# A change to a kernel

A Trainium2 kernel in raw Bass. Each change is traced through the code before it is run; then its result is given, and at the end why.

## The inputs

From the reference program:

~~~python
kernel_name = 'mk_adaln_d1_jaxref_r8_ce9e51'
~~~

The reference program's inputs, by name, type and shape:

~~~text
L0_attn_x: float32 [8, 512, 128]
L0_attn_W_in: float32 [256, 128]
L0_attn_W_state: float32 [128, 128]
L0_attn_W_dt: float32 [128, 128]
L0_attn_b_dt: float32 [128]
L0_attn_A_log: float32 [128]
L0_attn_W_C: float32 [128, 128]
L0_attn_D: float32 [128]
L0_attn_W_out: float32 [128, 128]
L0_ffn_Wq: float32 [128, 128]
L0_ffn_bq: float32 [128]
L0_ffn_Wk: float32 [128, 128]
L0_ffn_bk: float32 [128]
L0_ffn_Wv: float32 [128, 128]
L0_ffn_bv: float32 [128]
L0_ffn_Wo: float32 [128, 128]
L0_ffn_bo: float32 [128]
L0_ffn_Wg: float32 [128, 8]
L0_ffn_bg: float32 [8]
L0_ffn_W1: float32 [8, 128, 512]
L0_ffn_b1: float32 [8, 512]
L0_ffn_W2: float32 [8, 512, 128]
L0_ffn_b2: float32 [8, 128]
L0_ffn_g1: float32 [128]
L0_ffn_be1: float32 [128]
L0_ffn_g2: float32 [128]
L0_ffn_be2: float32 [128]
L0_c: float32 [8, 128]
L0_wmod: float32 [128, 768]
~~~

## The kernel

This version passes the check below. Parts that the changes do not touch are left out, as marked.

~~~python
from contextlib import ExitStack
import concourse.bass as bass
from concourse import mybir
ALU = mybir.AluOpType
ACT = mybir.ActivationFunctionType
AX = mybir.AxisListType
F32 = mybir.dt.float32
F32R = mybir.dt.float32r
I32 = mybir.dt.int32
P = 128
LN_EPS = 1e-5
RATE_EPS = 1e-4
DT_MAX = 10.0
DT_CLAMP = 20.0
MIN_GATE = 0.25
BANK = 512
SMAX_BANKS = 3
PV_AT = 1
STACK_STEP = 2
class Queue:
    def __init__(self, sem):
        self.sem, self.count, self.steps, self.met = sem, 0, [], {}
    def wait(self, *marks):
        for sem, value in marks:
            if self.met.get(sem.name, 0) < value:
                self.met[sem.name] = value
                self.steps.append(lambda e, s=sem, v=value: e.wait_ge(s, v))
    def do(self, instruction, after=(), signal=True):
        self.wait(*after)
        if not signal:
            self.steps.append(instruction)
            return None
        self.count += 1
        self.steps.append(lambda e: instruction(e).then_inc(self.sem, 1))
        return (self.sem, self.count)
    def dma(self, stream, out, in_, after=()):
        self.wait(*after)
        stream.count += 16
        self.steps.append(lambda e: e.dma_start(out, in_).then_inc(stream.sem, 16))
        return (stream.sem, stream.count)
    def play(self, engine):
        for step in self.steps:
            step(engine)
class Stream:
    def __init__(self, sem):
        self.sem, self.count = sem, 0
class Slot:
    def __init__(self, ap):
        self.ap, self.marks, self.held = ap, (), False
    @property
    def free(self):
        return self.marks
    @free.setter
    def free(self, marks):
        self.marks, self.held = tuple(marks), False
class Ring:
    def __init__(self, slots):
        self.slots, self.n = slots, 0
    def ready(self):
        return not all(slot.held for slot in self.slots)
    def take(self):
        assert self.ready(), "all slots taken"
        while self.slots[self.n % len(self.slots)].held:
            self.n += 1
        slot = self.slots[self.n % len(self.slots)]
        self.n += 1
        slot.held = True
        return slot
    def get(self):
        while not self.ready():
            yield
        return self.take()
class Region:
    def __init__(self, nc, start):
        self.nc, self.at = nc, start
    def place(self, name, shape, dtype=F32):
        size = 4
        for n in shape[1:]:
            size *= n
        start = (self.at + 31) // 32 * 32
        self.at = start + size
        assert self.at <= self.nc.sbuf_usable_end, (name, self.at)
        return self.nc.alloc_sbuf_tensor_at(name, shape, dtype, offset=start)
def pause(steps):
    for _ in range(steps):
        yield
def chained(parts):
    for part in parts:
        yield from part
def run_beside(parts, at_once):
    running, parts = [], list(parts)
    while parts or running:
        if parts and len(running) < at_once:
            running.append(parts.pop(0))
        for part in list(running):
            if next(part, "ended") == "ended":
                running.remove(part)
def adaln_block(nc, a, out):
    B, L, D = a["x"].shape
    TB = L // P
    NT = B * TB
    H = 16
    HD = D // H
    G4 = 4
    E, _, FF = a["W1"].shape
    NF = FF // P
    K = 2
    SCORE_SCALE = float(HD) ** -0.5
    DEEP = 4
    LEAD = 24
    NUMBERS = 8
    GROUPS = ((0, B - 2), (B - 2, B))
    assert D == P and L == BANK and H == G4 * G4 and 3 * HD < 32
    tiles_of = [(K * L * (hi - lo) + E * (P - 1)) // P for lo, hi in GROUPS]
    x_tiles = a["x"].rearrange("b (i p) d -> b p i d", p=P)
    out_tiles = out.rearrange("b (i p) d -> b p i d", p=P)
    sorted_x = [nc.dram_tensor(f"sorted_x{n}", [t * P, D], F32).ap() for n, t in enumerate(tiles_of)]
    sorted_y = [nc.dram_tensor(f"sorted_y{n}", [t * P, D], F32).ap() for n, t in enumerate(tiles_of)]
    with ExitStack() as scope:
        sem = lambda name: scope.enter_context(nc.semaphore(name))
        pe, act, dve, pool, sp = (Queue(sem(n)) for n in ("pe_done", "act_done", "dve_done", "pool_done", "sp_done"))
        stream = lambda name: Stream(sem(name))
        s_first, s_ssm, s_consts = stream("first_in"), stream("ssm_weights_in"), stream("consts_in")
        s_zero, s_moe = stream("zeroed"), stream("moe_weights_in")
        s_ones = stream("ones_row_in")
        s_x = [stream(f"x_in_{b}") for b in range(B)]
        s_stack = [stream(f"stack_in_{n}") for n in range(2)]
        s_max = [stream(f"max_in_{n}") for n in range(4)]
        s_scatter = [stream(f"scattered_{n}") for n in range(2)]
        s_load = [stream(f"sorted_x_in_{n}") for n in range(4)]
        s_store = [stream(f"sorted_y_out_{n}") for n in range(4)]
        s_gather = [stream(f"gathered_{n}") for n in range(2)]
        s_out = [stream(f"out_stored_{n}") for n in range(2)]
        psum = scope.enter_context(nc.psum_tensor("psum", [P, 8, BANK], F32))
        banks = [Slot(psum[:, n, :]) for n in range(8)]
        keep = Region(nc, nc.sbuf_base)
        X = keep.place("X", [P, NT, D])
        ident = keep.place("ident", [P, P])
        rows = keep.place("rows", [P, B, 4, D])
        SB, CB, GG, GBE = range(4)
        vec_names = ["b_dt", "A_log", "Dskip", "bq", "bq_rot", "bk", "bk_rot", "bv"]
        vecs = keep.place("vecs_sb", [P, len(vec_names)])
        row_names = ["bo", "g1", "be1", "g2", "be2"]
        row_pack = keep.place("row_pack_sb", [P, len(row_names) * D + 2 * E])
        rowc = row_pack[:, 0:len(row_names) * D].rearrange("p (n d) -> p n d", d=D)
        bg_row = row_pack[:, len(row_names) * D:len(row_names) * D + E]
        pri_row = row_pack[:, len(row_names) * D + E:len(row_names) * D + 2 * E]
        W_Q, W_QR, W_K, W_KR, W_V, W_O = range(6)
        widths = [6 * D, L, L, P, E, E * NF]
        consts = keep.place("consts_sb", [P, sum(widths)])
        Wqkv, cos_t, sin_t, before, Wg, b1c = (consts[:, sum(widths[:n]):sum(widths[:n + 1])] for n in range(len(widths)))
# ... lines 152 to 167 left out
        QS, KS = [None, None], [None, None]
        KS[0] = keep.place("KS0", [P, G4, L], F32R)
        experts_at = keep.at
        QS[0] = keep.place("QS0", [P, H, L], F32R)
        late_at = keep.at
        KS[1] = keep.place("KS1", [P, G4, L], F32R)
        QS[1] = keep.place("QS1", [P, H, L], F32R)
        rest_at = keep.at
        ssm = Region(nc, rest_at)
        gate = ssm.place("gate", [P, B, L])
        Wssm = ssm.place("Wssm", [P, 6, D])
        W_INU, W_GATE, W_STATE, W_DT, W_C, W_OUT = range(6)
# ... lines 180 to 182 left out
        setup = Region(nc, ssm.at)
        ssm_work = [{n: ssm.place(f"{n}_{i}", [P, L]) for n in ("dt", "ed")} for i in range(DEEP)]
        first_pack = setup.place("first_pack_sb", [P, B + 6 * D])
        cT, wmod = first_pack[:, 0:B], first_pack[:, B:B + 6 * D].rearrange("c (n d) -> c n d", n=6)
        silu_c = setup.place("silu_c", [P, B])
        silu_cb = setup.place("silu_cb", [P, B, P])
        bv_b = setup.place("bv_b", [P, P])
        gates = setup.place("gates", [P, 2, B, D])
        gsign = setup.place("gsign", [P, 2, B, D])
        stats_a = setup.place("stats_a", [P, DEEP, TB, 6])
        mv_a = setup.place("mv_a", [P, DEEP, TB, 2])
        rstd_a = setup.place("rstd_a", [P, DEEP, TB])
        xn_a = setup.place("xn_a", [P, DEEP, TB, D])
        early_at = ssm.at
        early = Region(nc, early_at)
        vaug0 = early.place("vaug0", [P, TB, H, 32])
        h2T_slot = Slot(early.place("h2T", [P, L]))
        rope = [early.place(f"rope{i}", [P, L]) for i in range(2)]
        hi = early.place("hi", [P, L], F32R)
        lo = early.place("lo", [P, L], F32R)
        stats_b = early.place("stats_b", [P, 2, TB, 6])
        mv_b = early.place("mv_b", [P, 2, TB, 2])
        rstd_b = early.place("rstd_b", [P, 2, TB])
        constrow = early.place("constrow", [G4 * TB, 2, P])
        col = lambda name: vecs[:, vec_names.index(name):vec_names.index(name) + 1]
        row = lambda name: rowc[:, row_names.index(name), :]
        over_tiles = lambda ap: ap.unsqueeze(1).to_broadcast([P, TB, D])
        tiles = lambda t, b: t[:, b * TB:(b + 1) * TB, :]
        flat = lambda ap: ap.rearrange("p i d -> p (i d)")
        sp.dma(s_first, first_pack[:, :], a["first_pack"])
        first_in = act.dma(s_first, ident[:, :], a["ident"])
        x_in = [sp.dma(s_x[0], tiles(X, 0), x_tiles[0])]
        sp.dma(s_ssm, Wssm[:, :, :], a["ssm_pack"].rearrange("c (n d) -> c n d", d=D))
        sp.dma(s_ssm, vecs[:, :], a["vecs"])
        ssm_in = sp.dma(s_ssm, row_pack[:, :], a["row_pack"].partition_broadcast(P))
        x_in += [sp.dma(s_x[b], tiles(X, b), x_tiles[b]) for b in range(1, B)]
        sp.dma(s_consts, consts[:, :], a["consts"])
        consts_in = sp.dma(s_consts, tile_no[:, :], a["tile_no"][:, 0:max(tiles_of)])
        half_set = dve.do(lambda e: e.memset(half[:, :], -0.5))
        ones_set = dve.do(lambda e: e.memset(ones[:, :], 1.0))
        cleared = [{}, {}]
        def clear_stacks(i):
            for t in (QS[i], KS[i]):
                for j in range(0, t.shape[1], 4):
                    cleared[i] = pool.do(lambda e, t=t, j=j: e.memset(t[:, j:j + 4, :].bitcast(F32), 0.0))
                    yield
        for _ in clear_stacks(0):
            pass
        for n, t in enumerate(tiles_of):
            zeroed = sp.dma(s_zero, sorted_x[n].rearrange("(p r) d -> p (r d)", p=P),
                            QS[0][:, :, :].bitcast(F32).rearrange("p h t -> p (h t)")[:, 0:t * D], [cleared[0]])
        def chain(queue):
            last = [()]
            def step(instruction, after=()):
                mark = queue.do(instruction, [*last[0], *after])
                last[0] = (mark,)
                return mark
            return step
        def normalise(src, dst, stats, mv, rstd, after, free):
            for i in range(TB):
                seen = dve.do(lambda e, i=i: e.bn_stats(stats[:, i, :], src[:, i, :]), [*after, *free])
            for i in range(TB):
                summed = dve.do(lambda e, i=i: e.bn_aggr(mv[:, i, :], stats[:, i, :]), [seen])
            with_eps = pool.do(lambda e: e.tensor_scalar(rstd[:, :], mv[:, :, 1], LN_EPS, None, ALU.add), [summed])
            powered = pool.do(lambda e: e.tensor_tensor(rstd[:, :], rstd[:, :], half[:, :], ALU.pow), [with_eps, half_set])
            yield
            yield
            yield
            for i in range(TB):
                done = dve.do(lambda e, i=i: e.tensor_scalar(
                    dst[:, i, :], src[:, i, :], mv[:, i, 0:1], rstd[:, i:i + 1], ALU.subtract, ALU.mult), [powered])
            return done
        def transpose_tiles(src, bank, after):
            for i in range(TB):
                done = pe.do(lambda e, i=i: e.transpose(bank.ap[:, i * P:(i + 1) * P], src(i), ident[:, :]),
                             [*after, *bank.free], signal=i == TB - 1)
            return done
        def per_tile_product(bank, lhsT, rhs, after, width=D):
            for i in range(TB):
                done = pe.do(lambda e, i=i: e.matmul(bank.ap[:, i * width:(i + 1) * width], lhsT(i), rhs, start=True, stop=True),
                             [*after, *bank.free], signal=i == TB - 1)
            return done
# ... lines 265 to 267 left out
        mod_sa = dve.do(lambda e: e.tensor_copy(modc[:, 0, :], banks[0].ap[:, 0:B]), [mods])
        mod_ready = dve.do(lambda e: e.tensor_scalar(modc[:, 1, :], banks[0].ap[:, B:2 * B], 1.0, None, ALU.add), [mods])
        banks[0].free = (mod_sa, mod_ready)
        made_ready = {}
        def make_rows():
            for b in range(B):
                spread = dve.do(lambda e, b=b: e.tensor_scalar(silu_cb[:, b, :], ones[:, :], silu_c[:, b:b + 1], None, ALU.mult), [silued, ones_set])
            yield
            for b in range(B):
# ... lines 277 to 288 left out
            yield
            m = dve.do(lambda e: e.tensor_scalar(g, g, MIN_GATE, None, ALU.max), [m])
            yield
            m = dve.do(lambda e: e.scalar_tensor_tensor(out=g, in0=sgn, scalar=-1.0, in1=g, op0=ALU.add, op1=ALU.mult), [m])
            gates_ready = m
            yield
            made_ready["cb"] = pool.do(lambda e: e.tensor_scalar(rows[:, :, CB, :], rows[:, :, CB, :], 1.0, 1.0, ALU.add, ALU.mult), [sb_cb])
            over_rows = lambda ap: ap.unsqueeze(1).to_broadcast([P, B, D])
            made_ready["Wout"] = dve.do(lambda e: e.tensor_tensor(Wout_b[:, :, :], gates[:, 0, :, :], over_rows(Wssm[:, W_OUT, :]), ALU.mult), [gates_ready, ssm_in])
            yield
            gg = pool.do(lambda e: e.tensor_tensor(rows[:, :, GG, :], gates[:, 1, :, :], over_rows(row("g2")), ALU.mult), [gates_ready, ssm_in, gb_in])
            made_ready["gg"] = pool.do(lambda e: e.tensor_tensor(rows[:, :, GBE, :], gates[:, 1, :, :], over_rows(row("be2")), ALU.mult), [gg])
            fused_bank = banks[6]
            for n, wi in enumerate((W_STATE, W_DT)):
                fused = pe.do(lambda e, n=n, wi=wi: e.matmul(fused_bank.ap[:, n * D:(n + 1) * D], Wssm[:, W_INU, :], Wssm[:, wi, :], start=True, stop=True), [ssm_in, *fused_bank.free])
            made_ready["fused"] = dve.do(lambda e: e.tensor_copy(Wfused[:, :, :].rearrange("p n d -> p (n d)"), fused_bank.ap[:, 0:2 * D]), [fused])
            fused_bank.free = (made_ready["fused"],)
            m = dve.do(lambda e: e.scalar_tensor_tensor(out=rate3[:, 0:1], in0=col("A_log"), scalar=-1.0, in1=col("A_log"), op0=ALU.mult, op1=ALU.min), [ssm_in])
            made_ready["A"] = dve.do(lambda e: e.tensor_scalar(rate3[:, 1:2], col("A_log"), 0.0, None, ALU.max), [m])
            yield from clear_stacks(1)
            bv_spread = dve.do(lambda e: e.tensor_scalar(bv_b[:, :], ones[:, :], col("bv"), None, ALU.mult), [ssm_in, ones_set])
            row_bank = banks[7]
            bv_wo = pe.do(lambda e: e.matmul(row_bank.ap[:, 0:D], bv_b[:, :], Wqkv[:, W_O, :], start=True, stop=True), [bv_spread, consts_in, *row_bank.free])
            made_ready["attn_row"] = dve.do(lambda e: e.tensor_tensor(attn_row[:, :], row_bank.ap[:, 0:D], row("bo"), ALU.add), [bv_wo])
            row_bank.free = (made_ready["attn_row"],)
            yield
        hT_in, gated, x2_in = {}, {}, {}
        a_free = [() for _ in range(DEEP)]
        turn_banks, gate_banks = Ring(banks[0:3]), Ring(banks[3:6])
        def first_part(b):
            s = b % DEEP
            xn = xn_a[:, s]
            normed = yield from normalise(tiles(X, b), xn, stats_a[:, s], mv_a[:, s], rstd_a[:, s], [x_in[b]], a_free[s])
            yield
            bank = turn_banks.take()
            turned = transpose_tiles(lambda i: xn[:, i, :], bank, [normed, first_in])
            a_free[s] = (turned,)
            yield
# ... lines 327 to 334 left out
            out_bank.free = (gated[b],)
        run_beside([make_rows()] + [first_part(b) for b in range(B)], DEEP + 1)
        first_done = [(q.sem, q.count) for q in (pe, act, dve, pool)]
        act.steps.append(lambda e: e.preload_act_table_set("natural_log_exp_and_others"))
        m = act.do(lambda e: e.activation(rate3[:, 2:3], rate3[:, 0:1], ACT.Exp), [made_ready["A"]])
# ... lines 340 to 343 left out
        for bank in banks:
# ... lines 345 to 347 left out
        ssm_ends = []
        def second_part(b):
            s = b % DEEP
            dt, ed, z = ssm_work[s]["dt"], ssm_work[s]["ed"], gate[:, b, :]
            free = ssm_free[s]
            bank_dt = dt_banks.take()
            p_dt = pe.do(lambda e: e.matmul(bank_dt.ap, Wfused[:, 1, :], hT[:, b, :], start=True, stop=True), [hT_in[b], made_ready["fused"], *bank_dt.free])
            yield
            m = dve.do(lambda e: e.tensor_scalar(dt[:, :], bank_dt.ap, col("b_dt"), DT_CLAMP, ALU.add, ALU.min), [p_dt, *free["dt"]])
            bank_dt.free = (m,)
            yield
            m = act.do(lambda e: e.activation(ed[:, :], dt[:, :], ACT.Exp), [m, *free["ed"]])
            m = act.do(lambda e: e.activation(dt[:, :], ed[:, :], ACT.Ln, bias=1.0), [m])
            yield
            m = pool.do(lambda e: e.tensor_scalar(ed[:, :], dt[:, :], DT_MAX, negrate[:, 0:1], ALU.min, ALU.mult), [m, rate_ready])
            yield
            m = act.do(lambda e: e.activation(ed[:, :], ed[:, :], ACT.Exp), [m])
            bank_b = b_banks.take()
            p_b = pe.do(lambda e: e.matmul(bank_b.ap, Wfused[:, 0, :], hT[:, b, :], start=True, stop=True), [*bank_b.free])
            yield
            m = dve.do(lambda e: e.tensor_scalar(ed[:, :], ed[:, :], 0.0, 1.0, ALU.max, ALU.min), [m])
            m = dve.do(lambda e: e.scalar_tensor_tensor(out=dt[:, :], in0=ed[:, :], scalar=-1.0, in1=bank_b.ap, op0=ALU.add, op1=ALU.mult), [m, p_b])
            bank_b.free = (m,)
            yield
            m = dve.do(lambda e: e.tensor_tensor_scan(dt[:, :], ed[:, :], dt[:, :], 0.0, ALU.mult, ALU.subtract), [m])
            free["ed"] = (m,)
            yield
            bank_y = y_banks.take()
            p_y = pe.do(lambda e: e.matmul(bank_y.ap, Wssm[:, W_C, :], dt[:, :], start=True, stop=True), [m, *bank_y.free])
            free["dt"] = (p_y,)
            yield
            m = dve.do(lambda e: e.tensor_tensor(z, bank_y.ap, z, ALU.mult), [p_y, gated[b]])
            bank_y.free = (m,)
            yield
            m = dve.do(lambda e: e.scalar_tensor_tensor(out=z, in0=hT[:, b, :], scalar=col("Dskip"), in1=z, op0=ALU.mult, op1=ALU.add), [m])
            yield
            bank_o = o_banks.take()
            p_o = per_tile_product(bank_o, lambda i: z[:, i * P:(i + 1) * P], Wout_b[:, b, :], [m, made_ready["Wout"]])
            yield
            x2_in[b] = dve.do(lambda e: e.tensor_tensor(flat(tiles(X, b)), flat(tiles(X, b)), bank_o.ap, ALU.add), [p_o])
            bank_o.free = (x2_in[b],)
            ssm_ends[:] = [x2_in[b], p_o]
        HI1, HI2, LO, MAXROW = 0, HD, 2 * HD, 3 * HD
        VW = 32
        ones_row, zero_row = constrow[:, 1, :], constrow[:, 0, :]
        row_set = [dve.do(lambda e: e.memset(zero_row, 0.0), first_done), dve.do(lambda e: e.memset(ones_row, 1.0), first_done)]
        for i in range(2):
            for g in range(G4):
                r = 32 * g + MAXROW
                ones_in = sp.dma(s_ones, KS[i][r:r + 1, :, :].bitcast(F32), ones_row, [*row_set, cleared[i], zeroed])
        v_ones = pool.do(lambda e: e.memset(vaug0[:, :, :, HD:VW], 0.0), first_done)
        v_ones = pool.do(lambda e: e.memset(vaug0[:, :, :, HD:HD + 1], 1.0), [v_ones])
        v_set = [(v_ones,), None]
        stack_read = [(), ()]
        v_read = [(), ()]
        held = {k: () for k in ("hi", "lo", "max0", "max1", "oT", "ao0", "ao1", "rs", "rope0", "rope1", "small", "slots")}
        ready, sent, x1_in, routed = {}, {}, {}, {}
        collected = [0] * B
        left = set()
        def prepare(b):
            s, hs = b % 2, tiles(X1, b)
            vaug_b = vaug[s] if b else vaug0
            while b not in x2_in:
                yield
            normed = yield from normalise(tiles(X, b), hs, stats_b[:, 0], mv_b[:, 0], rstd_b[:, 0], [x2_in[b], *(ssm_done if b else first_done)], ())
            m = pool.do(lambda e: e.tensor_tensor(hs, hs, over_tiles(rows[:, b, CB, :]), ALU.mult), [normed, made_ready["cb"]])
            yield
            h2_in = pool.do(lambda e: e.tensor_tensor(hs, hs, over_tiles(rows[:, b, SB, :]), ALU.add), [m])
            yield from pause(5)
            bank, slot = (yield from misc.get()), h2T_slot
            turned = transpose_tiles(lambda i: hs[:, i, :], bank, [h2_in])
            h2T = slot.ap
            h2T_in = act.do(lambda e: e.activation(h2T[:, :], bank.ap, ACT.Copy), [turned, *slot.free])
            bank.free = (h2T_in,)
            yield
            yield
            for n, (wp, wr, bp, br) in enumerate(((W_Q, W_QR, "bq", "bq_rot"), (W_K, W_KR, "bk", "bk_rot"))):
                def rope_half(j, w_, bias, table):
                    bank = yield from misc.get()
                    p = pe.do(lambda e: e.matmul(bank.ap, Wqkv[:, w_, :], h2T[:, :], start=True, stop=True), [h2T_in, *bank.free])
                    m = dve.do(lambda e: e.scalar_tensor_tensor(out=rope[j][:, :], in0=bank.ap, scalar=col(bias), in1=table[:, :],
                                                                op0=ALU.add, op1=ALU.mult), [p, *held[f"rope{j}"]])
                    bank.free = (m,)
                    return m
                m1 = yield from rope_half(0, wp, bp, cos_t)
                yield
                yield
                m2 = yield from rope_half(1, wr, br, sin_t)
                yield
                yield
                m3 = pool.do(lambda e: e.tensor_tensor(rope[0][:, :], rope[0][:, :], rope[1][:, :], ALU.add), [m1, m2])
                held["rope1"] = (m3,)
                yield
                yield
                m4 = dve.do(lambda e: e.tensor_copy(hi[:, :], rope[0][:, :]), [m3, *held["hi"]])
                yield
                m5 = pool.do(lambda e: e.tensor_tensor(lo[:, :], rope[0][:, :], hi[:, :].bitcast(F32), ALU.subtract), [m4, *held["lo"]])
                held["rope0"] = (m5,)
                yield
                while b - 2 not in left and b >= 2:
                    yield
                rows_of = ((HI1, hi), (HI2, hi), (LO, lo)) if n == 0 else ((HI1, hi), (LO, hi), (HI2, lo))
                if n == 0:
                    for g in range(G4):
                        r = 32 * g + MAXROW
                        sp.dma(s_stack[s], QS[s][r:r + 1, g * G4:(g + 1) * G4, :].bitcast(F32), zero_row, [*row_set, cleared[s], zeroed, *stack_read[s]])
                        if g % 2:
                            yield
                for r, part in rows_of:
                    for g in range(G4):
                        r0 = 32 * g + r
                        dst = QS[s][r0:r0 + HD, g * G4:(g + 1) * G4, :] if n == 0 else KS[s][r0:r0 + HD, :, :]
                        stacked = sp.dma(s_stack[s], dst.bitcast(F32), part[32 * g:32 * g + 32, :].bitcast(F32),
                                         [m4 if part is hi else m5, cleared[s], zeroed, *stack_read[s]])
                        if g % STACK_STEP == STACK_STEP - 1:
                            yield
                held["hi"] = held["lo"] = (stacked,)
                yield
            v_bank = yield from misc.get()
            p_v = per_tile_product(v_bank, lambda i: h2T[:, i * P:(i + 1) * P], Wqkv[:, W_V, :], [h2T_in])
            slot.free = (p_v,)
            yield
            v_in = act.do(lambda e: e.activation(vaug_b[:, :, :, 0:HD], v_bank.ap.rearrange("p (i h d) -> p i h d", i=TB, h=H), ACT.Copy), [p_v, *v_set[s], *v_read[s]])
            v_bank.free = (v_in,)
            ready[b] = (stacked, v_in, h2_in)
            yield
        run_beside([*(second_part(b) for b in range(DEEP)), prepare(0), *(second_part(b) for b in range(DEEP, B))], DEEP + 1)
        ssm_done = [*ssm_ends, (pool.sem, pool.count), (act.sem, act.count), (dve.sem, dve.count)]
        for bank in banks:
            bank.free = (*bank.free, *ssm_done)
        mid = Region(nc, rest_at)
        vaug = [vaug0, mid.place("vaug1", [P, TB, H, VW])]
        PT = Ring([Slot(mid.place(f"PT{i}", [P, L])) for i in range(8)])
        turned_x = Ring([Slot(mid.place(f"turned_x{i}", [P, L])) for i in range(2)])
        negmax = mid.place("negmax", [P, 2, G4 * TB])
        maxT = mid.place("maxT", [G4 * TB, 2, P], F32R)
        oT = mid.place("oT", [P, L])
        rsum = mid.place("rsum", [P, TB, G4])
        ao = mid.place("ao", [P, 2, TB, D])
        lg = mid.place("lg", [P, TB, E])
        t8 = mid.place("t8", [P, 2, TB, E])
        t1 = mid.place("t1", [P, 6, TB])
        NTG = max(h - l for l, h in GROUPS) * TB
        sorting = mid
        counts = sorting.place("counts", [P, E * NTG])
# ... lines 493 to 496 left out
        compared = sorting.place("compared", [1, max(tiles_of), E])
        tile_expert = sorting.place("tile_expert", [1, max(tiles_of)])
        assert mid.at <= early_at
        smax_banks, score_banks, pv_banks = Ring(banks[0:SMAX_BANKS]), Ring(banks[SMAX_BANKS:5]), Ring(banks[5:6])
        v_ones = pool.do(lambda e: e.memset(vaug[1][:, :, :, HD:VW], 0.0), ssm_done)
        v_ones = pool.do(lambda e: e.memset(vaug[1][:, :, :, HD:HD + 1], 1.0), [v_ones])
        v_set[1] = (v_ones,)
        def maxima():
            pending = []
            for n, (b, g) in enumerate(units):
                s, t = b % 2, n % 2
                while b not in ready:
                    yield
                for G in range(G4):
                    h = g * G4 + G
                    for i in range(TB):
                        bank = smax_banks.take()
                        p_s = pe.do(lambda e, G=G, h=h, i=i, k=bank, s=s: e.matmul(k.ap, QS[s][:, h, i * P:(i + 1) * P], KS[s][:, G, :], start=True, stop=True),
                                    [ready[b][0], ones_in, *bank.free])
                        found = dve.do(lambda e, c=G * TB + i, k=bank, t=t: e.tensor_reduce(negmax[:, t, c:c + 1], k.ap, AX.X, ALU.max, negate=True), [p_s, *held[f"max{t}"]])
                        bank.free = (found,)
                        if pending and G * TB + i >= 1 and (pending[0][0] or misc.ready()):
                            pending.pop(0)[1]()
                        yield
                state = {}
                def turn(t=t, found=found, state=state):
                    bank = state["bank"] = misc.take()
                    state["turned"] = pe.do(lambda e: e.transpose(bank.ap[0:G4 * TB, 0:P], negmax[:, t, :], ident[:, :]), [found, *bank.free])
                    m = dve.do(lambda e: e.tensor_copy(maxT[:, t, :], bank.ap[0:G4 * TB, 0:P]), [state["turned"], *held[f"max{t}"]])
                    bank.free = (m,)
                    state["m"] = m
                def send(n=n, b=b, g=g, s=s, t=t, state=state, last=p_s):
                    r = 32 * g + MAXROW
                    sent[n] = sp.dma(s_max[n % 4], QS[s][r:r + 1, g * G4:(g + 1) * G4, :].bitcast(F32), maxT[:, t, :].bitcast(F32), [state["m"], last])
                    held[f"max{t}"] = (sent[n],)
                pending = [(False, turn), (True, send)]
            while pending:
                if pending[0][0] or misc.ready():
                    pending.pop(0)[1]()
                yield
        def collect(b, g, t_in):
            yield
            yield
            bank = yield from misc.get()
            turned = transpose_tiles(lambda i: oT[:, i * P:(i + 1) * P], bank, [t_in])
            held["oT"] = (turned,)
            o = bank.ap.rearrange("p (i j r) -> p i j r", i=TB, j=G4)
            yield
            m = dve.do(lambda e: e.reciprocal(rsum[:, :, :].unsqueeze(3), o[:, :, :, HD:HD + 1]), [turned, *held["rs"]])
            dst = ao[:, b % 2, :, 32 * g:32 * g + 32].rearrange("p i (j d) -> p i j d", j=G4)
            m = dve.do(lambda e: e.tensor_tensor(dst, o[:, :, :, 0:HD], rsum[:, :, :].unsqueeze(3).to_broadcast([P, TB, G4, HD]), ALU.mult), [m, *held[f"ao{b % 2}"]])
            bank.free = (m,)
            held["rs"] = (m,)
            held["ao_in"] = m
            collected[b] += 1
        def finish(b):
            hs, s = tiles(X1, b), b % 2
            bank, slot = (yield from misc.get()), turned_x.take()
            turned = transpose_tiles(lambda i: ao[:, s, i, :], bank, [held["ao_in"]])
            held[f"ao{s}"] = (turned,)
            m = act.do(lambda e: e.activation(slot.ap[:, :], bank.ap, ACT.Copy), [turned, *slot.free])
            bank.free = (m,)
            added = pool.do(lambda e: e.tensor_tensor(hs, hs, over_tiles(attn_row[:, :]), ALU.add), [ready[b][2], made_ready["attn_row"]])
            yield
            yield
            out_bank = yield from misc.get()
            p_o = per_tile_product(out_bank, lambda i: slot.ap[:, i * P:(i + 1) * P], Wqkv[:, W_O, :], [m])
            slot.free = (p_o,)
# ... lines 565 to 567 left out
            yield
            dst = tiles(X1, b)
            normed = yield from normalise(hs, dst, stats_b[:, 1], mv_b[:, 1], rstd_b[:, 1], [m], ())
            m = pool.do(lambda e: e.tensor_tensor(dst, dst, over_tiles(row("g1")), ALU.mult), [normed])
            yield
            x1_in[b] = pool.do(lambda e: e.tensor_tensor(dst, dst, over_tiles(row("be1")), ALU.add), [m])
            yield from pause(6)
        def route(b):
            bank, slot = (yield from misc.get()), turned_x.take()
            turned = transpose_tiles(lambda i: X1[:, b * TB + i, :], bank, [x1_in[b]])
            x1T_in = act.do(lambda e: e.activation(slot.ap[:, :], bank.ap, ACT.Copy), [turned, *slot.free])
            bank.free = (x1T_in,)
            yield
            yield
            gate_bank = yield from misc.get()
            p_g = per_tile_product(gate_bank, lambda i: slot.ap[:, i * P:(i + 1) * P], Wg[:, :], [x1T_in], width=E)
            slot.free = (p_g,)
# ... lines 585 to 590 left out
            v = chain(dve)
            m = v(lambda e: e.tensor_tensor(lg[:, :, :], gate_bank.ap[:, 0:TB * E].rearrange("p (i e) -> p i e", e=E), erow(bg_row[:, :]), ALU.add), [p_g, *held["small"]])
            gate_bank.free = (m,)
            v(lambda e: e.tensor_reduce(top, lg[:, :, :], AX.X, ALU.max))
            m = v(lambda e: e.tensor_tensor(lg[:, :, :], lg[:, :, :], wide(top), ALU.subtract))
            m = act.do(lambda e: e.activation(lg[:, :, :], lg[:, :, :], ACT.Exp), [m])
            yield
# ... lines 598 to 615 left out
            for k, best in enumerate((best0, best1)):
                m = v(lambda e, k=k, best=best: e.tensor_tensor(share[k][:, b * TB:(b + 1) * TB], best, inverse, ALU.mult))
            held["small"] = (m,)
            routed[b] = m
            yield
        scattered, tiles_known = {}, {}
        def sort_tokens(n, ring):
# ... lines 623 to 627 left out
            v = chain(dve)
            v(lambda e: e.tensor_tensor(run, hot[0][:, :, t0:t0 + nt], hot[1][:, :, t0:t0 + nt], ALU.add), [routed[b1 - 1], *held["slots"]])
            bank_r, bank_c = (yield from ring.get()), (yield from ring.get())
            p_r = pe.do(lambda e: e.matmul(bank_r.ap[:, 0:E * nt], before[:, :], flat_r, start=True, stop=True), [(dve.sem, dve.count), *bank_r.free])
            p_c = pe.do(lambda e: e.matmul(bank_c.ap[:, 0:E * nt], ones[:, :], flat_r, start=True, stop=True), [*bank_c.free])
# ... lines 633 to 640 left out
            v(lambda e: e.tensor_copy(n_of[:, 0:1], last[:, 0:1]))
            v(lambda e: e.tensor_tensor(n_of[:, 1:E], last[:, 1:E], last[:, 0:E - 1], ALU.subtract))
            v(lambda e: e.tensor_scalar(tmp, n_of, float(P - 1), None, ALU.add))
            v(lambda e: e.tensor_copy(e8i[:, :], tmp))
            yield
            v(lambda e: e.tensor_scalar(e8i[:, :], e8i[:, :], P.bit_length() - 1, None, ALU.logical_shift_right))
            v(lambda e: e.tensor_copy(tiles_e, e8i[:, :]))
            v(lambda e: e.tensor_tensor_scan(ends, ones[:, 0:E], tiles_e, 0.0, ALU.mult, ALU.add))
            yield
            v(lambda e: e.tensor_tensor(tmp, ends, tiles_e, ALU.subtract))
            v(lambda e: e.scalar_tensor_tensor(out=start, in0=tmp, scalar=float(P), in1=last, op0=ALU.mult, op1=ALU.subtract))
            v(lambda e: e.tensor_tensor(start, start, n_of, ALU.add))
            yield
            v(lambda e: e.tensor_tensor(run, run, cnt, ALU.subtract))
            v(lambda e: e.tensor_tensor(run, run, start.unsqueeze(2).to_broadcast([P, E, nt]), ALU.add))
            yield
# ... lines 657 to 668 left out
            v(lambda e: e.tensor_reduce(tile_expert[:, 0:nj], cmp, AX.X, ALU.add))
            v(lambda e: e.tensor_scalar(tile_expert[:, 0:nj], tile_expert[:, 0:nj], float(E - 1), None, ALU.min))
            tiles_known[n] = v(lambda e: e.tensor_copy(expert_of[n][:, :], tile_expert[:, 0:nj]))
            held["slots"] = (tiles_known[n],)
            yield
            for t in range(t0, t0 + nt):
                for k in range(K):
                    pool.wait(placed, zeroed, x1_in[b1 - 1])
                    s_scatter[n].count += 16
                    pool.steps.append(lambda e, t=t, k=k: e.indirect_dma_start(
                        sorted_x[n], bass.IndirectOffsetOnAxis(ap=slot_of[k][:, t:t + 1], axis=0), X1[:, t, :], None).then_inc(s_scatter[n].sem, 16))
                    yield
            scattered[n] = (s_scatter[n].sem, s_scatter[n].count)
        units = [(b, g) for b in range(B) for g in range(G4)]
        ahead = maxima()
        preparing = chained(prepare(b) for b in range(1, B))
        for _ in range(LEAD):
            next(ahead)
# ... lines 687 to 692 left out
        assert B % 2 == 0
        def step_first(parts):
            while parts:
                if next(parts[0], "ended") != "ended":
                    return
                parts.pop(0)
        def step_later():
            step_first(collecting)
            step_first(later)
        def after_collect(b):
            while collected[b] < G4:
                yield
            yield from finish(b)
        for n, (b, g) in enumerate(units):
            s = b % 2
            acc = pv_banks.take()
            def values(kt, slots):
                for G, (slot, mark) in enumerate(slots):
                    h = g * G4 + G
                    last = pe.do(lambda e, G=G, h=h, t=slot, s=s, acc=acc: e.matmul(
                        acc.ap[32 * G:32 * G + 32, :], vaug[s][:, kt, h, :], t.ap[:, :], start=kt == 0, stop=kt == TB - 1),
                        [mark, ready[b][1], *acc.free])
                    slot.free = (last,)
                return last
            waiting = None
            for kt in range(TB):
                slots = []
                for G in range(G4):
                    h = g * G4 + G
# ... lines 722 to 726 left out
                    slots.append((slot, m))
                    if waiting and G == PV_AT:
                        values(*waiting)
                    next(preparing, None)
                    next(ahead, None)
                    step_later()
                waiting = (kt, slots)
            last = values(*waiting)
            t_in = act.do(lambda e, k=acc: e.activation(oT[:, :], k.ap, ACT.Copy), [last, *held["oT"]])
# ... lines 736 to 765 left out
        for bank in banks[0:6]:
# ... lines 767 to 775 left out
            def expert(engine, j):
                j0 = j // NUMBERS * NUMBERS
                key = (engine, j0)
                if key not in numbers:
                    _, numbers[key] = nc.values_load_multi_w_load_instructions(
                        expert_of[n][0:1, j0:min(nj, j0 + NUMBERS)], engines=[engine], min_val=0, max_val=E - 1)
                return numbers[key][j - j0]
            def load(j):
                slot = xs.take()
                live[j] = {"x": slot, "x_in": sp.dma(s_load[j % 4], slot.ap[:, :], sorted_x[n][j * P:(j + 1) * P, :], [scattered[n], *slot.free])}
            def turn(j):
                t, bank, slot = live[j], x_banks.take(), xsT.take()
                p = pe.do(lambda e: e.transpose(bank.ap[:, 0:P], t["x"].ap[:, :], ident[:, :]), [t["x_in"], *bank.free])
                t["x"].free = (p,)
                t["xT"], t["xT_in"] = slot, dve.do(lambda e: e.tensor_copy(slot.ap[:, :], bank.ap[:, 0:P]), [p, *slot.free])
                bank.free = (t["xT_in"],)
            def up(j):
                t, bank, slot = live[j], h_banks.take(), raw.take()
                pe.wait(t["xT_in"], moe_in, tiles_known[n], *bank.free)
                def product(e):
                    return e.matmul(bank.ap, t["xT"].ap[:, :], W1[:, bass.ds(expert(mybir.EngineType.PE, j), 1), :].rearrange("p o f -> p (o f)"), start=True, stop=True)
                p = pe.do(product)
                t["xT"].free = (p,)
                t["raw"], t["raw_in"] = slot, dve.do(lambda e: e.tensor_copy(slot.ap[:, :], bank.ap), [p, *slot.free])
                bank.free = (t["raw_in"],)
            def turn_hidden(j):
                t, bank, slot = live[j], ht_banks.take(), act_h.take()
                p = transpose_tiles(lambda f: t["raw"].ap[:, f * P:(f + 1) * P], bank, [t["raw_in"]])
                t["raw"].free = (p,)
                act.wait(p, tiles_known[n], *slot.free)
                for f in range(NF):
                    def gelu(e, f=f):
                        return e.activation(slot.ap[:, f, :], bank.ap[:, f * P:(f + 1) * P], ACT.Gelu,
                                            bias=b1c[:, bass.ds(expert(mybir.EngineType.Activation, j), 1), f:f + 1].rearrange("p o f -> p (o f)"))
                    m = act.do(gelu)
                bank.free = (m,)
                t["h"], t["h_in"] = slot, m
# ... lines 813 to 818 left out
                def add_b2(e):
                    return e.tensor_tensor(slot.ap[:, :], bank.ap[:, 0:D], b2_rows[:, bass.ds(expert(mybir.EngineType.DVE, j), 1), :].rearrange("p o d -> p (o d)"), ALU.add)
# ... lines 821 to 830 left out
        def combine(b, n):
            s = b % 2
            t0 = b * TB
            for k in range(K):
                for i in range(TB):
                    pool.wait(*stored[n].values(), *back_free[s])
                    s_gather[s].count += 16
                    pool.steps.append(lambda e, k=k, i=i: e.indirect_dma_start(
                        back[k][:, s, i, :], None, sorted_y[n], bass.IndirectOffsetOnAxis(ap=slot_of[k][:, t0 + i:t0 + i + 1], axis=0)).then_inc(s_gather[s].sem, 16))
                    yield
            fetched = (s_gather[s].sem, s_gather[s].count)
# ... lines 842 to 858 left out
        for _ in expert_tiles(0):
# ... lines 860 to 865 left out
        for bank in banks[6:8]:
# ... lines 867 to 869 left out
        for _ in expert_tiles(1):
# ... lines 871 to 874 left out
        run_beside([combine(b, 1) for b in range(*GROUPS[1])], 2)
        sp.wait(*[(t.sem, t.count) for t in s_out])
        block = scope.enter_context(nc.Block())
        @block.sync
        def _(engine):
            sp.play(engine)
        @block.scalar
        def _(engine):
            act.play(engine)
        @block.vector
        def _(engine):
            dve.play(engine)
        @block.gpsimd
        def _(engine):
            pool.play(engine)
        @block.tensor
        def _(engine):
            pe.play(engine)
def _layout(inputs):
    import numpy as np
    g = {k: np.asarray(v) for k, v in inputs.items()}
    B, L, D = g["L0_attn_x"].shape
    E, _, FF = g["L0_ffn_W1"].shape
    H, HD = 16, D // 16
# ... lines 899 to 925 left out
def kernel(**inputs):
    import concourse.bacc as _bacc
    from concourse import mybir as _mybir
    from concourse.bass_utils import run_bass_kernel_spmd as _run
    arrays = _layout(inputs)
    nc = _bacc.Bacc("TRN2", target_bir_lowering=False, num_devices=1)
    aps = {k: nc.dram_tensor(f"in_{k}", v.shape, _mybir.dt.from_np(v.dtype), kind="ExternalInput").ap() for k, v in arrays.items()}
    out = nc.dram_tensor("out_0", arrays["x"].shape, _mybir.dt.float32, kind="ExternalOutput").ap()
    adaln_block(nc, aps, out)
    r = _run(nc, [{f"in_{k}": v for k, v in arrays.items()}], core_ids=[0])
    return r.results[0]["out_0"]
~~~

## The check

Each version is built for the chip and then run in the instruction-level simulator with its race detector on. The run must end, and the outputs must be finite and agree with the reference within bounds. A version can fail by a data race, a semaphore race, a deadlock, NaN or inf, wrong values, a read of memory that it has not written, or a refusal by the build. The simulator fills memory that was never written with NaN and refuses most reads of bytes that still belong to an earlier tile.

## Change 1, to the kernel above

~~~diff
--- before.py
+++ after.py
@@ -122,9 +122,9 @@
         stream = lambda name: Stream(sem(name))
         s_first, s_ssm, s_consts = stream("first_in"), stream("ssm_weights_in"), stream("consts_in")
         s_zero, s_moe = stream("zeroed"), stream("moe_weights_in")
-        s_ones = stream("ones_row_in")
+        s_ones = [stream(f"ones_row_in_{n}") for n in range(2)]
         s_x = [stream(f"x_in_{b}") for b in range(B)]
-        s_stack = [stream(f"stack_in_{n}") for n in range(2)]
+        s_stack = [[stream(f"stack_in_{n}_{g}") for g in range(4)] for n in range(2)]
         s_max = [stream(f"max_in_{n}") for n in range(4)]
         s_scatter = [stream(f"scattered_{n}") for n in range(2)]
         s_load = [stream(f"sorted_x_in_{n}") for n in range(4)]
@@ -198,8 +198,8 @@
         vaug0 = early.place("vaug0", [P, TB, H, 32])
         h2T_slot = Slot(early.place("h2T", [P, L]))
         rope = [early.place(f"rope{i}", [P, L]) for i in range(2)]
-        hi = early.place("hi", [P, L], F32R)
-        lo = early.place("lo", [P, L], F32R)
+        hi_of = [early.place(f"hi{n}", [P, L], F32R) for n in range(2)]
+        lo_of = [early.place(f"lo{n}", [P, L], F32R) for n in range(2)]
         stats_b = early.place("stats_b", [P, 2, TB, 6])
         mv_b = early.place("mv_b", [P, 2, TB, 2])
         rstd_b = early.place("rstd_b", [P, 2, TB])
@@ -305,7 +305,6 @@
             fused_bank.free = (made_ready["fused"],)
             m = dve.do(lambda e: e.scalar_tensor_tensor(out=rate3[:, 0:1], in0=col("A_log"), scalar=-1.0, in1=col("A_log"), op0=ALU.mult, op1=ALU.min), [ssm_in])
             made_ready["A"] = dve.do(lambda e: e.tensor_scalar(rate3[:, 1:2], col("A_log"), 0.0, None, ALU.max), [m])
-            yield from clear_stacks(1)
             bv_spread = dve.do(lambda e: e.tensor_scalar(bv_b[:, :], ones[:, :], col("bv"), None, ALU.mult), [ssm_in, ones_set])
             row_bank = banks[7]
             bv_wo = pe.do(lambda e: e.matmul(row_bank.ap[:, 0:D], bv_b[:, :], Wqkv[:, W_O, :], start=True, stop=True), [bv_spread, consts_in, *row_bank.free])
@@ -391,16 +390,18 @@
         VW = 32
         ones_row, zero_row = constrow[:, 1, :], constrow[:, 0, :]
         row_set = [dve.do(lambda e: e.memset(zero_row, 0.0), first_done), dve.do(lambda e: e.memset(ones_row, 1.0), first_done)]
-        for i in range(2):
+        def set_ones(i):
             for g in range(G4):
                 r = 32 * g + MAXROW
-                ones_in = sp.dma(s_ones, KS[i][r:r + 1, :, :].bitcast(F32), ones_row, [*row_set, cleared[i], zeroed])
+                ones_in[i] = sp.dma(s_ones[i], KS[i][r:r + 1, :, :].bitcast(F32), ones_row, [*row_set, cleared[i], zeroed])
+        ones_in = [None, None]
+        set_ones(0)
         v_ones = pool.do(lambda e: e.memset(vaug0[:, :, :, HD:VW], 0.0), first_done)
         v_ones = pool.do(lambda e: e.memset(vaug0[:, :, :, HD:HD + 1], 1.0), [v_ones])
         v_set = [(v_ones,), None]
         stack_read = [(), ()]
         v_read = [(), ()]
-        held = {k: () for k in ("hi", "lo", "max0", "max1", "oT", "ao0", "ao1", "rs", "rope0", "rope1", "small", "slots")}
+        held = {k: () for k in ("parts0", "parts1", "max0", "max1", "oT", "ao0", "ao1", "rs", "rope0", "rope1", "small", "slots")}
         ready, sent, x1_in, routed = {}, {}, {}, {}
         collected = [0] * B
         left = set()
@@ -422,6 +423,7 @@
             yield
             yield
             for n, (wp, wr, bp, br) in enumerate(((W_Q, W_QR, "bq", "bq_rot"), (W_K, W_KR, "bk", "bk_rot"))):
+                hi, lo = hi_of[n], lo_of[n]
                 def rope_half(j, w_, bias, table):
                     bank = yield from misc.get()
                     p = pe.do(lambda e: e.matmul(bank.ap, Wqkv[:, w_, :], h2T[:, :], start=True, stop=True), [h2T_in, *bank.free])
@@ -439,29 +441,32 @@
                 held["rope1"] = (m3,)
                 yield
                 yield
-                m4 = dve.do(lambda e: e.tensor_copy(hi[:, :], rope[0][:, :]), [m3, *held["hi"]])
-                yield
-                m5 = pool.do(lambda e: e.tensor_tensor(lo[:, :], rope[0][:, :], hi[:, :].bitcast(F32), ALU.subtract), [m4, *held["lo"]])
+                m4 = dve.do(lambda e: e.tensor_copy(hi[:, :], rope[0][:, :]), [m3, *held[f"parts{n}"]])
+                yield
+                m5 = pool.do(lambda e: e.tensor_tensor(lo[:, :], rope[0][:, :], hi[:, :].bitcast(F32), ALU.subtract), [m4, *held[f"parts{n}"]])
                 held["rope0"] = (m5,)
                 yield
                 while b - 2 not in left and b >= 2:
                     yield
                 rows_of = ((HI1, hi), (HI2, hi), (LO, lo)) if n == 0 else ((HI1, hi), (LO, hi), (HI2, lo))
-                if n == 0:
+                if n == 0 and b >= 2:
                     for g in range(G4):
                         r = 32 * g + MAXROW
-                        sp.dma(s_stack[s], QS[s][r:r + 1, g * G4:(g + 1) * G4, :].bitcast(F32), zero_row, [*row_set, cleared[s], zeroed, *stack_read[s]])
+                        sp.dma(s_stack[s][g], QS[s][r:r + 1, g * G4:(g + 1) * G4, :].bitcast(F32), zero_row, [*row_set, cleared[s], zeroed, *stack_read[s]])
                         if g % 2:
                             yield
-                for r, part in rows_of:
-                    for g in range(G4):
+                stacked = [None] * G4
+                for g in range(G4):
+                    for r, part in rows_of:
                         r0 = 32 * g + r
                         dst = QS[s][r0:r0 + HD, g * G4:(g + 1) * G4, :] if n == 0 else KS[s][r0:r0 + HD, :, :]
-                        stacked = sp.dma(s_stack[s], dst.bitcast(F32), part[32 * g:32 * g + 32, :].bitcast(F32),
-                                         [m4 if part is hi else m5, cleared[s], zeroed, *stack_read[s]])
-                        if g % STACK_STEP == STACK_STEP - 1:
+                        stacked[g] = sp.dma(s_stack[s][g], dst.bitcast(F32), part[32 * g:32 * g + 32, :].bitcast(F32),
+                                            [m4 if part is hi else m5, cleared[s], zeroed, *stack_read[s]])
+                        if r == LO:
                             yield
-                held["hi"] = held["lo"] = (stacked,)
+                    if g % 2:
+                        yield
+                held[f"parts{n}"] = tuple(stacked)
                 yield
             v_bank = yield from misc.get()
             p_v = per_tile_product(v_bank, lambda i: h2T[:, i * P:(i + 1) * P], Wqkv[:, W_V, :], [h2T_in])
@@ -471,7 +476,8 @@
             v_bank.free = (v_in,)
             ready[b] = (stacked, v_in, h2_in)
             yield
-        run_beside([*(second_part(b) for b in range(DEEP)), prepare(0), *(second_part(b) for b in range(DEEP, B))], DEEP + 1)
+        run_beside([*(second_part(b) for b in range(DEEP)), prepare(0), clear_stacks(1), *(second_part(b) for b in range(DEEP, B))], DEEP + 2)
+        set_ones(1)
         ssm_done = [*ssm_ends, (pool.sem, pool.count), (act.sem, act.count), (dve.sem, dve.count)]
         for bank in banks:
             bank.free = (*bank.free, *ssm_done)
@@ -512,7 +518,7 @@
                     for i in range(TB):
                         bank = smax_banks.take()
                         p_s = pe.do(lambda e, G=G, h=h, i=i, k=bank, s=s: e.matmul(k.ap, QS[s][:, h, i * P:(i + 1) * P], KS[s][:, G, :], start=True, stop=True),
-                                    [ready[b][0], ones_in, *bank.free])
+                                    [ready[b][0][g], ones_in[s], *bank.free])
                         found = dve.do(lambda e, c=G * TB + i, k=bank, t=t: e.tensor_reduce(negmax[:, t, c:c + 1], k.ap, AX.X, ALU.max, negate=True), [p_s, *held[f"max{t}"]])
                         bank.free = (found,)
                         if pending and G * TB + i >= 1 and (pending[0][0] or misc.ready()):
~~~

### Trace

1. Hunks in order.
- Streams: `s_ones` becomes two semaphores. `s_stack` becomes 2x4 semaphores, indexed by slot and head group.
- Early region: `hi`, `lo` become `hi_of[2]`, `lo_of[2]`.
- `make_rows`: `clear_stacks(1)` is removed.
- Ones rows: `set_ones(i)` fills `ones_in[i]`; only `set_ones(0)` runs there.
- `held`: keys `parts0`, `parts1` replace `hi`, `lo`.
- `prepare`: picks `hi, lo` by n. Zero rows are sent only for b >= 2. The stack DMAs go group by group, and `stacked` is a list of four marks.
- `run_beside`: gains `clear_stacks(1)` and width `DEEP + 2`; `set_ones(1)` follows it.
- `maxima`: waits `ready[b][0][g], ones_in[s]`.

2. Space. Two more [P, 512] 4-byte tiles add 4096 bytes to `early`. Lines 152 to 167 and 180 to 182 are left out, so no total can be formed. `assert mid.at <= early_at` is untouched, since `early_at` does not move.

3. Names. `ones_in = [None, None]` is executed before `set_ones(0)`, so the function finds the list. Each `s_ones[i]` gets four DMAs, 64 in all, and `ones_in[i]` carries 64. A wait for the full total is sound. `cleared[1]` is `{}` until the clear runs; its readers are `set_ones(1)` and `prepare(1)` onwards, all emitted after `run_beside` has exhausted `clear_stacks(1)`. Closed.

4. Width of `run_beside`. Could `second_part(4)` reuse `ssm_work[0]` too soon? `second_part` takes 12 calls; part b starts in round b+1 for b < 4. `prepare(0)` starts in round 5 and the clear in round 6. The clear yields 1 (KS) + 4 (QS) times, so it ends on its sixth call, round 11. In round 12 five parts run, so `second_part(4)` is added, and part 0 makes its last call before it in that round. Part 0 set `free["dt"]` in call 8 and `free["ed"]` in call 7; part 4 reads them in calls 2 and 3, rounds 13 and 14. Parts 5, 6, 7 start in rounds 13, 14, 15, just as parts 1, 2, 3 end. A part 8 would start in round 16 beside part 4, which would be bad. The zeroing DMA bounds B: `[:, 0:t * D]` must lie in 16*512 = 8192 columns, so t <= 64. B = 10 gives at least 64 plus the expert padding, and `assert B % 2 == 0` rules out B = 9, so B <= 8. Closed. Bank takes stay one part per round, with older parts freeing first.

5. Zero rows no longer sent for b < 2. The MAXROW rows of QS[0] and QS[1] are then those of the memsets, and each QS stack DMA writes rows HI1, HI2, LO only. The matmul reaches the memset through `cleared[s]` on the SP queue. For QS it is written and zero.

6. What do the four marks cover? In `prepare(0)`, n=0, group g: three DMAs on `s_stack[0][g]`, giving 48. They write QS[0] rows 32g..32g+23 at heads 4g..4g+3. n=1: three more, giving 96, writing `KS[s][r0:r0 + HD, :, :]`, which is rows 32g..32g+23 of KS[0] at all four G. `ready[0][0]` is four marks, each 96 on its own semaphore.

7. Does a unit read only its own group's bytes? The matmul is `QS[s][:, h, i * P:(i + 1) * P], KS[s][:, G, :]`. For unit (0, 0), G = 0, i = 0: QS[0] at head 0, all 128 partitions. Only group 0's DMAs write head columns 0..3, so QS is covered. The moving operand is KS[0] at G = 0, also all 128 partitions. Its rows 32..55, 64..87 and 96..119 are written by the DMAs of groups 1, 2 and 3, on `s_stack[0][1]`, `[2]`, `[3]`.

8. Is there another wait which orders those writes? The matmul waits `ready[0][0][0]` (s_stack[0][0] >= 96), `ones_in[0]`, and `bank.free`, which holds compute marks from `ssm_done` but no stack semaphore. PE has waited on no other stack semaphore before. The SP queue issued group 0's K DMAs first and groups 1 to 3 afterwards; nothing awaits the latter. The Trainium skill's DMA page says that nothing orders DMAs across the engines and that only the completion semaphore says that data has landed. So the PE read of KS[0] partitions 32..119 is unordered with nine DMA writes. The old single mark `stacked` was the full count of all of them; the split lost this.

9. Are the values harmed? The QS rows opposite the foreign K rows are zero for that head, and KS holds memset zeros or finite data, so products stay zero. That guards the numbers, not the overlap of accesses. Middle trip: unit (0, 1) waits group 1 only; groups 2 and 3 are still unobserved. Last: unit (0, 3) has waited all four.

10. Reuse of `hi_of[0]`. After n=0 `held["parts0"]` holds (s_stack[0][g], 48). The n=1 DMAs go on the same semaphores up to 96 without waiting for the 48, since `m4` of n=1 waits `parts1`, empty for b=0. `prepare(1)` then writes `hi_of[0]` after a wait for 48. Can n=1's increments meet it? Yes: the same skill page warns that two DMAs in flight on one semaphore can let an earlier threshold pass early. Has DVE seen 96 by then? `m4` of `prepare(1)` comes about 18 calls in; group 3 is unseen on the printed lines (687 to 692 are left out). This is a second fault, a semaphore race, on the path after the first maxima.

11. Moved clear. KS[1] and QS[1] are memset on Pool in `run_beside`; `set_ones(1)` and the stack DMAs wait `cleared[1]`. The Pool memsets are plain SBUF writes, legal there. Closed.

12. Weighing. The step 8 fault stands at the first maxima matmul of unit (0, 0), before the reuse of `hi_of[0]` in `prepare(1)`, and no wait orders it on any schedule. The step 10 fault comes later. The forecast is a data race on KS[0] between the stack DMAs of groups 1 to 3 and the maxima matmul.

Verdict before the run: it fails with a data race (chance of passing: 6 in 100).

### Result

The version read memory that it had not written, or went out of bounds.

~~~text
RuntimeError: Attempt to read data for sbuf tensor hi0_102 (id: 59) accessed memory that's potentially conflicting with
  - xn_a_97 (line 83, 
~~~

## Trying a fix

The message, cut after "(line 83,", says that a read of `hi0_102` met bytes still owned by `xn_a_97`: `hi_of[0]` was read unwritten. `hi, lo = hi_of[n], lo_of[n]` set this off. The lambdas of `m4` and `m5` run only in `play`, when `hi` and `lo` are already the tiles of n=1. All copies and subtractions therefore write `hi1` and `lo1`. `sp.dma` slices `part` at once, so the n=0 DMAs read `hi0` and `lo0`, laid over `setup`. Each lambda must bind its own tile; only these two use the rebound names. The patch also mends two faults that the trace found: step 8, by all four marks in `maxima`, and step 10, by saving both `parts` marks only after n=1, at full counts.

~~~diff
--- before.py
+++ after.py
@@ -442,7 +442,7 @@
                 yield
                 yield
-                m4 = dve.do(lambda e: e.tensor_copy(hi[:, :], rope[0][:, :]), [m3, *held[f"parts{n}"]])
-                yield
-                m5 = pool.do(lambda e: e.tensor_tensor(lo[:, :], rope[0][:, :], hi[:, :].bitcast(F32), ALU.subtract), [m4, *held[f"parts{n}"]])
+                m4 = dve.do(lambda e, hi=hi: e.tensor_copy(hi[:, :], rope[0][:, :]), [m3, *held[f"parts{n}"]])
+                yield
+                m5 = pool.do(lambda e, hi=hi, lo=lo: e.tensor_tensor(lo[:, :], rope[0][:, :], hi[:, :].bitcast(F32), ALU.subtract), [m4, *held[f"parts{n}"]])
                 held["rope0"] = (m5,)
                 yield
@@ -467,5 +467,6 @@
                     if g % 2:
                         yield
-                held[f"parts{n}"] = tuple(stacked)
+                if n == 1:
+                    held["parts0"] = held["parts1"] = tuple(stacked)
                 yield
             v_bank = yield from misc.get()
@@ -519,5 +520,5 @@
                         bank = smax_banks.take()
                         p_s = pe.do(lambda e, G=G, h=h, i=i, k=bank, s=s: e.matmul(k.ap, QS[s][:, h, i * P:(i + 1) * P], KS[s][:, G, :], start=True, stop=True),
-                                    [ready[b][0][g], ones_in[s], *bank.free])
+                                    [*ready[b][0], ones_in[s], *bank.free])
                         found = dve.do(lambda e, c=G * TB + i, k=bank, t=t: e.tensor_reduce(negmax[:, t, c:c + 1], k.ap, AX.X, ALU.max, negate=True), [p_s, *held[f"max{t}"]])
                         bank.free = (found,)
~~~

Each pair is now written before its DMAs read it. The first maxima matmul waits for all four counts of 96, which cover every write to KS[0]. No wait stops at 48 any longer, and increments for b + 2 should follow the PE's waits through `stack_read`, likely set on left-out lines. The remaining risk is there too: `early` is 4096 bytes longer, and a later tile may overlap its moved end without a wait. Chance of passing: 80 in 100.

The patched version passed the check.

The run confirms the whole patch, though no hunk alone; it was not run on a chip. The bindings cure the fault. Added order: unit (0, 0) also waits for other groups' Q DMAs, and `hi_of[0]` for K DMAs, giving up the overlap by group. Corrections: `lo0` starts past the end of `setup`; `rows_of` uses the names too, at once; `ones_in[0]` covers the ones rows of `KS[0]`. `stack_read` was guessed from left-out lines.

## Why change 1 failed

The deciding rule is Python's and shows in the code: a closure reads its variable when it is called, and `Queue.play` calls the recorded lambdas last. Before the change one `hi` and one `lo` were placed once and never rebound, so late lookup was harmless. By the code, a chip would be harmed too: `QS` would be filled from stale bytes, with no error (not run).

The trace in hindsight. Step 1 recorded "picks `hi, lo` by n", but no later step asked who writes `hi_of[0]`. Step 3 checked only `ones_in` and `cleared`. Neighbouring code binds loop names with `i=i` or `k=bank`, a hint that the missing default mattered.

Step 10 says `prepare(1)` "then writes `hi_of[0]`". As played, that version writes `hi_of[1]`, so the early threshold of 48 would guard the wrong tile; it becomes a fault of `hi_of[0]` once the names are bound. Step 9 holds for the K rows of other groups, but says nothing of the group's own Q rows, which are filled from stale bytes.

Step 8's unordered read stands in the code, but no run reported it: the first stopped at the read of `hi_of[0]`, whose DMA is issued before the maxima. Step 12 therefore forecast failure rightly, but the wrong fault.

To carry over. When a change makes a fixed buffer name one that is reassigned before the recorded lambdas run, check that each deferred lambda that uses it has its own value bound, by a default or by the argument of an enclosing function, and compare it with DMA operands evaluated at once.
